# A change to a kernel

A Trainium2 kernel in raw Bass. Each change is traced through the code before it is run; then its result is given, and at the end why.

## The inputs

From the reference program:

~~~python
kernel_name = 'mk_flamingo_gated_d4_seqx_r8_42c45b'
~~~

The reference program's inputs, by name, type and shape:

~~~text
x: float32 [32, 128, 128]
ctx_1024: float32 [32, 128, 128]
mask_Bx1x1xS2_ik0: int32 [32, 1, 1, 128]
mask_1x1xSxS2_ff0: float32 [1, 1, 128, 128]
g_xattn: float32 [4]
g_ffn: float32 [4]
L0_xattn_Wq: float32 [128, 128]
L0_xattn_bq: float32 [128]
L0_xattn_Wk: float32 [128, 128]
L0_xattn_bk: float32 [128]
L0_xattn_Wv: float32 [128, 128]
L0_xattn_bv: float32 [128]
L0_xattn_Wo: float32 [128, 128]
L0_xattn_bo: float32 [128]
L0_ffn_router_w: float32 [8, 128]
L0_ffn_router_b: float32 [8]
L0_ffn_expert_weights: float32 [8, 128, 128]
L1_xattn_w_q: float32 [1024, 128]
L1_xattn_w_k: float32 [1024, 128]
L1_xattn_w_v: float32 [1024, 128]
L1_xattn_w_o: float32 [128, 1024]
L1_ffn_Wr: float32 [128, 8]
L1_ffn_W1: float32 [8, 128, 512]
L1_ffn_b1: float32 [8, 512]
L1_ffn_W2: float32 [8, 512, 128]
L1_ffn_b2: float32 [8, 128]
L2_xattn_Wq: float32 [128, 128]
L2_xattn_bq: float32 [128]
L2_xattn_Wk: float32 [128, 128]
L2_xattn_bk: float32 [128]
L2_xattn_Wv: float32 [128, 128]
L2_xattn_bv: float32 [128]
L2_xattn_Wo: float32 [128, 128]
L2_xattn_bo: float32 [128]
L2_ffn_rW1: float32 [128, 256]
L2_ffn_rb1: float32 [256]
L2_ffn_rW2: float32 [256, 4]
L2_ffn_rb2: float32 [4]
L2_ffn_We1: float32 [4, 128, 512]
L2_ffn_be1: float32 [4, 512]
L2_ffn_We2: float32 [4, 512, 128]
L2_ffn_be2: float32 [4, 128]
L3_xattn_Wq: float32 [128, 128]
L3_xattn_bq: float32 [128]
L3_xattn_Wk: float32 [128, 128]
L3_xattn_bk: float32 [128]
L3_xattn_Wv: float32 [8, 8]
L3_xattn_bv: float32 [8]
L3_xattn_Wo: float32 [128, 8]
L3_xattn_bo: float32 [128]
L3_ffn_w1: float32 [512, 128]
L3_ffn_conv_w: float32 [512, 1, 3]
L3_ffn_conv_b: float32 [512]
L3_ffn_w2: float32 [128, 512]
~~~

## The kernel

This version passes the check below. Parts that the changes do not touch are left out, as marked.

~~~python
import numpy as np
import concourse.bass as bass
from concourse import mybir
from contextlib import ExitStack
F32 = mybir.dt.float32
BF16 = mybir.dt.bfloat16
I32 = mybir.dt.int32
ALU = mybir.AluOpType
ACT = mybir.ActivationFunctionType
X_AXIS = mybir.AxisListType.X
NB, S, D = 32, 128, 128
NP = NB // 2
P = 128
# ... lines 14 to 20 left out
def wait(eng, sem, value):
    if isinstance(value, int) and value <= 0:
        return
    eng.wait_ge(sem, value)
def walk(eng, body):
    for b in (-2, -1, 0, 1):
        body(b, b % 2, b, b // 2)
    with eng.Fori(1, NB // 2 - 1) as i:
        for u in range(2):
            body(i * 2 + u, u, None, i)
    for b in (NB - 2, NB - 1):
        body(b, b % 2, b, b // 2)
def pairs(eng, body, n=NB):
    for b in (0, 1):
        body(b, b, 0)
    with eng.Fori(1, n // 2) as i:
        for u in range(2):
            body(i * 2 + u, u, i)
def ahead(eng, first, second, n=NB, lead=1):
# ... lines 40 to 52 left out
def inside(fixed, low, high=NB - 1):
    return fixed is None or low <= fixed <= high
class Chain:
    def __init__(self, eng, sem):
        self.eng, self.sem, self.count = eng, sem, 0
    def __call__(self, ins):
        self.count += 1
        ins.then_inc(self.sem, 1)
        self.eng.wait_ge(self.sem, self.count)
def cols(t, b, n):
    return t[:, bass.ds(b * n, n)]
class Loads:
    def __init__(self, nc, name):
        self.sem, self.total = nc.alloc_semaphore(f"loaded_{name}"), 0
# ... lines 67 to 70 left out
    st.small = {}
# ... lines 72 to 74 left out
        st.small[layer] = dict(w_q=tile("w_q", [P, D]), w_k=tile("w_k", [P, D]), w_v=tile("w_v", [P, D]),
                               w_o=tile("w_o", [P, D]),
                               b_q=tile("b_q", [P, 1]), b_k=tile("b_k", [P, 1]), b_v=tile("b_v", [P, D]),
                               b_o=tile("b_o", [P, D]))
    st.linear = dict(w_e=sb("w_e_f0", [P, 8, D]), w_r=sb("w_r_f0", [P, 8]), b_r=sb("b_r_f0", [P, 8]))
    st.wide = dict(w_q=sb("w_q_1", [P, H * DKW]), w_k=sb("w_k_1", [P, H * DKW]), w_v=sb("w_v_1", [P, H * DKW]),
                   w_o=sb("w_o_1", [P, H // 2, D]))
    st.capacity = dict(w_r=sb("w_r_f1", [P, 8]), b1=sb("b1_f1", [P, 8, 4]), b2=sb("b2_f1", [P, 8]))
    st.gelu = dict(r_w1=sb("r_w1_f2", [P, 2 * D]), r_w2=sb("r_w2_f2", [P, 2, 4]), r_b1=sb("r_b1_f2", [P, 2]),
                   r_b2=sb("r_b2_f2", [P, 4]), w1=sb("w1_f2", [P, 4, 512]), w2=sb("w2_f2", [P, 4, 4, D]),
                   b1=sb("b1_f2", [P, 16]), b2=sb("b2_f2", [P, 4 * D]))
    st.conv = dict(w1=sb("w1_f3", [P, 512]), w2=sb("w2_f3", [P, 512]), taps=sb("taps_f3", [P, 3, 512]),
                   conv_b=sb("conv_b_f3", [P, 512]),
                   w_tap=sb("w_tap_f3", [P, 3, 512]), w2_int=sb("w2_int_f3", [P, 4, D], BF16),
                   bias3=sb("bias3_f3", [P, 512], BF16), out_scale=sb("out_scale_f3", [P, 1]))
    st.loads = {n: Loads(nc, n) for n in ("attn0", "linear", "wide", "capacity", "attn2", "gelu", "attn3", "conv")}
# ... lines 91 to 142 left out
        def sem(n):
            return nc.alloc_semaphore(n)
        x_in, g_in, zeroed, consts = [sem(f"x_in{c}") for c in range(4)], sem("g_in"), sem("zeroed"), sem("consts")
        w_zero, swapped = sem("w_zero"), sem("swapped")
        block = ctx.enter_context(nc.Block())
        chunk = NB // 4
        @block.sync
        def _(sp):
            for c in range(4):
                sp.dma_start(st.x[:, c * chunk * D:(c + 1) * chunk * D].rearrange("p (b d) -> p b d", d=D),
                             arg["x"][c * chunk:(c + 1) * chunk].rearrange("b p d -> p b d")).then_inc(x_in[c], 16)
            sp.wait_ge(w_zero, 1)
            load_small(st, arg, sp, 0)
            load_linear(st, arg, sp)
# ... lines 157 to 195 left out
        def _(act):
            act.dma_start(st.gates[:, 0:4], arg["g_xattn"].partition_broadcast(P)).then_inc(g_in, 16)
            act.dma_start(st.gates[:, 4:8], arg["g_ffn"].partition_broadcast(P)).then_inc(g_in, 16)
            act.wait_ge(g_in, 32)
            nc.scalar.activation(st.tanh_g[:, :], st.gates[:, :], ACT.Tanh)
        @block.vector
        def _(dve):
            dve.wait_ge(consts, 1)
            nc.vector.tensor_copy(st.identb[:, :], st.ident[:, :])
            for c in range(4):
                dve.wait_ge(x_in[c], 16)
                for b in range(c * chunk, (c + 1) * chunk):
                    nc.vector.bn_stats(cols(st.stats, b, 6), cols(st.x, b, D))
            nc.vector.tensor_reduce(st.hmask4[:, :], st.hmask[:, :].rearrange("p (g j) -> p j g", j=4), axis=X_AXIS, op=ALU.add)
            nc.vector.tensor_reduce(st.ident32[:, :], st.ident[:, :].rearrange("p (g t) -> p t g", t=32), axis=X_AXIS, op=ALU.add)
def norm_scalars(nc, st, ctx, tag):
    chain, var_ready, std_ready, rstd_ready = (nc.alloc_semaphore(f"{n}_{tag}")
                                               for n in ("ln_chain", "ln_var", "ln_std", "ln_rstd"))
    s6 = st.stats[:, :].rearrange("p (b s) -> p b s", s=6)
    def on_vector(dve):
        link = Chain(dve, chain)
# ... lines 217 to 237 left out
def attention_small(nc, st, arg, layer, mask=None, select=False):
    GW = GB * S
    KV0, TQ0 = (4, NG) if select else (EARLY, 1)
    with ExitStack() as ctx:
        def sb(n, shape, dt=F32):
            return ctx.enter_context(nc.sbuf_tensor(f"{n}_{layer}", shape, dt))
        def ps(n, width, dt=F32):
            return ctx.enter_context(nc.psum_tensor(f"{n}_{layer}", [P, width], dt))
        def sem(n):
            return nc.alloc_semaphore(f"{n}_{layer}")
# ... lines 248 to 252 left out
        v_pad, spread, ones_pad, ones_b, own_rows = st.v_pad, st.spread, st.ones_pad, st.ones_b, st.own_rows
# ... lines 254 to 288 left out
        block = ctx.enter_context(nc.Block())
        gate = st.tanh_g[:, layer:layer + 1]
        scale = 1.0 / np.sqrt(float(DK))
        tiled = mask == "pairs"
        def real(b):
            return 0 <= b < NB
# ... lines 295 to 304 left out
        def _(sp):
            for c in range(NG):
                wait(sp, s["v_done"], c - 3)
                sp.dma_start(ctx_t[:, c % 4, :].rearrange("p (b k) -> p b k", b=GB),
                             arg["ctx_t"][c * GB:(c + 1) * GB].rearrange("b d k -> d b k")).then_inc(ctx_in[c % 4], 16)
# ... lines 310 to 345 left out
                p.tensor_copy(high, neg).then_inc(s["split"], 1)
                pool.wait_ge(s["split"], 3 * b + 1)
                p.tensor_tensor(left, neg, high, ALU.subtract).then_inc(s["split"], 1)
                pool.wait_ge(s["split"], 3 * b + 2)
                p.tensor_copy(mid, left).then_inc(s["split"], 1)
# ... lines 351 to 505 left out
            def project_out(b):
                if not real(b):
                    return
                pe.wait_ge(s["heads_ready"], b + 1)
                nc.tensor.matmul(heads[b % 2][:, 0:D], heads_t[:, b % 2, :], w_o[:, :], start=True, stop=True) \
                    .then_inc(s["y_done"], 1)
# ... lines 512 to 578 left out
            def exponents(b, pair):
                if not real(b):
                    return
                act.wait_ge(s["st_done"], 2 * b + pair + 1)
                wait(act, s["sums_done"], b - 1)
                bias = {"bias": key_cols[:, b:b + 1]} if mask == "keys" else {}
                nc.scalar.activation(probs[:, b % 2, pair, :], turned[:, :], ACT.Exp, **bias).then_inc(s["exp_done"], 1)
# ... lines 586 to 600 left out
        def _(dve):
# ... lines 602 to 604 left out
            def normalise(c):
                wait(dve, s["xt_done"], c - 1)
                for u in range(GB):
                    b = c * GB + u
                    last = v.tensor_scalar(xn[:, c % 2, u * D:(u + 1) * D], cols(st.x, b, D), cols(st.mean, b, 1),
                                           cols(st.rstd, b, 1), ALU.subtract, ALU.mult)
                last.then_inc(s["xn_done"], 1)
# ... lines 612 to 653 left out
            def add_result(b):
# ... lines 655 to 658 left out
                xb = cols(st.x, b, D)
# ... lines 660 to 678 left out
class Feed:
    def __init__(self, nc, st, ctx, tag, banks):
        self.nc, self.st, self.banks = nc, st, banks
        self.xn = ctx.enter_context(nc.sbuf_tensor(f"xn_{tag}", [P, 2, 2 * D], F32))
        self.xn_t = ctx.enter_context(nc.sbuf_tensor(f"xn_t_{tag}", [P, 2, 2 * S], F32))
        self.xn_done, self.xt_done, self.xnt_done = (
            nc.alloc_semaphore(f"{n}_{tag}") for n in ("xn_done", "xt_done", "xnt_done"))
# ... lines 686 to 688 left out
    def normalise(self, p, r):
        st = self.st
        for u in range(2):
            last = self.nc.vector.tensor_scalar(
                self.xn[:, r, u * D:(u + 1) * D], st.x[:, bass.ds(p * 2 * D + u * D, D)],
                st.mean[:, bass.ds(p * 2 + u, 1)], st.rstd[:, bass.ds(p * 2 + u, 1)], ALU.subtract, ALU.mult)
        return last
# ... lines 696 to 702 left out
    def scalar(self, act, p, r, base, out=None):
# ... lines 704 to 709 left out
        def sb(n, width):
            return ctx.enter_context(nc.sbuf_tensor(f"{n}_{tag}", [P, width], F32))
# ... lines 712 to 757 left out
def linear_experts(nc, st, arg):
    E, EPS = 8, 1e-10
    with ExitStack() as ctx:
        def sb(n, shape, dt=F32):
            return ctx.enter_context(nc.sbuf_tensor(f"{n}_f0", shape, dt))
        def ps(n):
            return ctx.enter_context(nc.psum_tensor(f"{n}_f0", [P, 512], F32))
        def sem(n):
            return nc.alloc_semaphore(f"{n}_f0")
# ... lines 767 to 769 left out
        bank = [ps(f"bank{i}") for i in range(8)]
        xt_ps, xt_ps2, logits = bank[0], bank[1], bank[2]
        direct = [[bank[4], bank[5]], [bank[0], bank[1]]]
        scaled = [[bank[6], bank[7]], [bank[2], bank[3]]]
        const, logit_done, direct_done, scaled_done, z_done, x_done, weights_done, chain = (
# ... lines 775 to 780 left out
        block = ctx.enter_context(nc.Block())
# ... lines 782 to 785 left out
        def _(sp):
            load_later_stages(st, arg, sp)
        @block.gpsimd
        def _(pool):
            router.pool(pool).then_inc(const, 1)
            def fold(p, r, half):
# ... lines 792 to 799 left out
                for u in range(2):
                    pool.wait_ge(folded[u], p * 2 + 2)
                    pool.wait_ge(summed[u], p * 4 + 4)
                    xb = st.x[:, bass.ds(p * 2 * D + u * D, D)]
# ... lines 804 to 835 left out
        def _(act):
# ... lines 837 to 840 left out
            def weigh(p, r, half):
                for u in range(2):
                    act.wait_ge(scaled_done, p * 2 + (u + 1))
                    wait(act, x_done, p * 2 + (u - 3))
                    for e in range(4):
                        last = nc.scalar.activation(z[:, r, u, e * D:(e + 1) * D], scaled[r][u][:, e * D:(e + 1) * D], ACT.Copy,
                                                    scale=weight_of(p, u, 4 + e))
# ... lines 848 to 850 left out
        def _(dve):
# ... lines 852 to 874 left out
            def add_experts(p, r, half):
                for e in range(4):
                    for u in range(2):
# ... lines 878 to 881 left out
                        xb = st.x[:, bass.ds(p * 2 * D + u * D, D)]
# ... lines 883 to 892 left out
def capacity_experts(nc, st, arg):
    E, HID, CAP = 8, 512, int(S / 8 * 1.25)
    WR = 4
    EC, HC, NS = E * CAP, HID // P, NB * CAP
    HALF = NS // 2
    with ExitStack() as ctx:
        def sb(n, shape, dt=F32):
            return ctx.enter_context(nc.sbuf_tensor(f"{n}_f1", shape, dt))
        def ps(n):
            return ctx.enter_context(nc.psum_tensor(f"{n}_f1", [P, 512], F32))
        def sem(n):
            return nc.alloc_semaphore(f"{n}_f1")
# ... lines 905 to 914 left out
        xt_ps, logits = ps("xt_ps"), ps("logits")
        bank = [ps(f"bank{i}") for i in range(6)]
# ... lines 917 to 924 left out
        block = ctx.enter_context(nc.Block())
        w1_d, w2_d = arg["L1_ffn_W1"], arg["L1_ffn_W2"]
        @block.sync
        def _(sp):
            for e in range(E):
                wait(sp, y_done, 2 * (e - WR + 1))
                sp.dma_start(w1[:, e % WR, :], w1_d[e]).then_inc(w_sem[e % WR], 16)
                sp.dma_start(w2[:, e % WR, :, :], w2_d[e].rearrange("(c p) d -> p c d", p=P)).then_inc(w_sem[e % WR], 16)
        @block.gpsimd
        def _(pool):
            for c in range(CAP):
                nc.gpsimd.memset(iota[:, c:c + 1], float(c))
            router.pool(pool).then_inc(const, 1)
            def pair_copy(p, r, half):
                wait(pool, row_done, p - 1)
                nc.gpsimd.tensor_copy(y_pair[:, r, :], y_slots[:, bass.ds(p * 2, 2), :, :].rearrange("p u e c -> p (u e c)")) \
                    .then_inc(yb_done, 1)
            pool.wait_ge(y_copied, 2 * E)
            pairs(pool, pair_copy, NP)
# ... lines 944 to 1009 left out
        def _(act):
# ... lines 1011 to 1024 left out
            for e in range(E):
                wait(act, y_done, 2 * (e - 1))
                for c in range(HC):
                    for h in range(2):
                        act.wait_ge(h_done, k + 1)
                        nc.scalar.activation(hidden[:, e % 2, c, h * HALF:(h + 1) * HALF], bank[k % 4][:, 0:HALF], ACT.Relu,
                                             bias=b1[:, e, c:c + 1]).then_inc(h_copied, 1)
                        k += 1
            def row_copy(p, r, half):
                act.wait_ge(row_done, p + 1)
                wait(act, out_done, p - 1)
                for u in range(2):
                    nc.scalar.activation(y_rows[:, r, u, :, :].rearrange("p a d -> p (a d)"), bank[2 * r + u][0:EC // 2, 0:2 * P],
                                         ACT.Copy)
                    nc.scalar.activation(scatter[:, r, u, :, :].rearrange("p a d -> p (a d)"),
                                         bank[2 * r + u][0:EC // 2, 2 * P:4 * P], ACT.Copy).then_inc(row_copied, 1)
            pairs(act, row_copy, NP)
        @block.vector
        def _(dve):
# ... lines 1044 to 1047 left out
            dve.wait_ge(const, 1)
            dve.wait_ge(st.loads["capacity"].sem, st.loads["capacity"].total)
            dve.wait_ge(logit_done, NP)
            router.vector(dve, link, logits, None)
            dve.sem_inc(count_done, 1)
# ... lines 1053 to 1064 left out
            def gather_feed(p, r, half):
                wait(dve, xs_done, p - 1)
                feed.normalise(p, r).then_inc(feed.xn_done, 1)
                selection(p, r).then_inc(sel_done, 1)
            dve.wait_ge(feed.xt_done, NP)
            pairs(dve, gather_feed, NP)
            for e in range(E):
                for h in range(2):
                    dve.wait_ge(y_done, 2 * e + h + 1)
                    v.tensor_scalar(y_slots[:, h * NB // 2:(h + 1) * NB // 2, e, :],
                                    bank[4 + h][:, 0:HALF].rearrange("p (b c) -> p b c", c=CAP), b2[:, e:e + 1], None,
                                    ALU.add).then_inc(y_copied, 1)
            def gated_selection(p, r):
# ... lines 1078 to 1080 left out
                v.tensor_tensor(select_g[:, r, :].rearrange("p (e c) -> p e c", c=CAP),
                                select[:, r, :].rearrange("p (e c) -> p e c", c=CAP),
                                cols(gate, p, 2 * E).unsqueeze(2).to_broadcast([P, 2 * E, CAP]), ALU.mult).then_inc(selg_done, 1)
            def residual(p, r):
                dve.wait_ge(out_done, p + 1)
                xp = cols(st.x, p, 2 * D)
                v.tensor_tensor(xp, bank[4 + r][:, 0:2 * D], xp, ALU.add).then_inc(x_scaled, 1)
                dve.wait_ge(x_scaled, p + 1)
                for u in range(2):
                    v.bn_stats(st.stats[:, bass.ds(p * 12 + u * 6, 6)], st.x[:, bass.ds(p * 2 * D + u * D, D)])
# ... lines 1091 to 1097 stand in the diff
        st.conv[n] for n in "w1 w2 taps conv_b w_tap w2_int bias3 out_scale".split())
    part = sb("part", [P, HID], BF16)
    w_sum, w_mean, w_inv = sb("w_sum", [P, 2]), sb("w_mean", [P, 2]), sb("w_inv", [P, 2])
    sums, tot_done = nc.alloc_semaphore("sums_cw"), nc.alloc_semaphore("tot_done_cw")
    def tensor(pe):
        pe.wait_ge(sums, 1)
        nc.tensor.matmul(tot[:, 0:2], st.ones[:, :], w_sum[:, :], start=True, stop=True).then_inc(tot_done, 1)
    def vector(dve, link):
        v = nc.vector
        dve.wait_ge(st.loads["conv"].sem, st.loads["conv"].total)
        link(v.tensor_reduce(w_sum[:, 0:1], w1[:, :], axis=X_AXIS, op=ALU.add, apply_absolute_value=True))
        link(v.tensor_reduce(w_sum[:, 1:2], w2[:, :], axis=X_AXIS, op=ALU.add, apply_absolute_value=True))
        dve.sem_inc(sums, 1)
        dve.wait_ge(tot_done, 1)
        link(v.tensor_scalar(w_mean[:, :], tot[:, 0:2], 1.0 / (HID * D), 1e-5, ALU.mult, ALU.max))
        link(v.reciprocal(w_inv[:, :], w_mean[:, :]))
        for k, w in enumerate((w1, w2)):
            link(v.tensor_scalar(w[:, :], w[:, :], w_inv[:, k:k + 1], MAGIC, ALU.mult, ALU.add))
            link(v.tensor_scalar(w[:, :], w[:, :], MAGIC - 1.0, MAGIC + 1.0, ALU.max, ALU.min))
# ... lines 1117 to 1123 stand in the diff
            if k == 0:
                link(v.tensor_scalar(bias3[:, :], part[:, :], row, None, ALU.mult))
            else:
                link(v.scalar_tensor_tensor(out=bias3[:, :], in0=part[:, :], scalar=row, in1=bias3[:, :],
                                            op0=ALU.mult, op1=ALU.add))
            link(v.tensor_tensor(conv_b[:, :], conv_b[:, :], part[:, :], ALU.subtract))
    return tensor, vector
def gelu_experts(nc, st, arg):
    E, HID, BLK = 4, 512, 4
    HC, NBLK, BT = HID // P, NB // 4, 4 * S
    with ExitStack() as ctx:
        def sb(n, shape, dt=F32):
            return ctx.enter_context(nc.sbuf_tensor(f"{n}_f2", shape, dt))
        def ps(n):
            return ctx.enter_context(nc.psum_tensor(f"{n}_f2", [P, 512], F32))
        def sem(n):
            return nc.alloc_semaphore(f"{n}_f2")
        r_w1, r_w2, r_b1, r_b2, w1, w2, b1, b2 = (st.gelu[n] for n in "r_w1 r_w2 r_b1 r_b2 w1 w2 b1 b2".split())
        loaded, n_loaded = st.loads["gelu"].sem, st.loads["gelu"].total
        xn_all = sb("xn_all", [P, NB * S])
# ... lines 1144 to 1146 left out
        xt_ps, logits = ps("xt_ps"), ps("logits")
        hb = [ps(f"hb{i}") for i in range(4)]
        yb = [ps("yb0"), ps("yb1")]
        (const, xn_copied, r_done, r_gelu, logit_done, h_done, h_gelu, y_done, y_biased, x_sem, chain) = (
            sem(n) for n in "const xn_copied r_done r_gelu logit_done h_done h_gelu y_done y_biased x_sem chain".split())
# ... lines 1152 to 1155 left out
        block = ctx.enter_context(nc.Block())
        @block.gpsimd
        def _(pool):
            router.pool(pool).then_inc(const, 1)
# ... lines 1160 to 1218 left out
        def _(act):
# ... lines 1220 to 1234 left out
            def gelu(k):
                for e in range(E):
                    m = k * E + e
                    wait(act, y_done, m - 1)
                    for c in range(HC):
                        act.wait_ge(h_done, m * HC + (c + 1))
# ... lines 1241 to 1246 left out
        def _(dve):
# ... lines 1248 to 1252 left out
            dve.wait_ge(const, 1)
# ... lines 1254 to 1258 left out
            def add_block(k):
                for e in range(E):
                    m = k * E + e
                    dve.wait_ge(y_done, m + 1)
                    wait(dve, x_sem, m * BLK - BLK)
                    v.tensor_tensor(y_sum[:, e % 2, :].rearrange("p (j d) -> p j d", d=D),
                                    yb[e % 2][:, :].rearrange("p (j d) -> p j d", d=D),
                                    b2[:, e * D:(e + 1) * D].unsqueeze(1).to_broadcast([P, BLK, D]), ALU.add).then_inc(y_biased, 1)
                    dve.wait_ge(y_biased, m + 1)
                    if not (isinstance(m, int) and m == 0):
                        dve.wait_ge(x_sem, m * BLK)
                    for j in range(BLK):
                        xb = st.x[:, bass.ds(k * BT + j * D, D)]
                        v.scalar_tensor_tensor(out=xb, in0=y_sum[:, e % 2, j * D:(j + 1) * D],
                                               scalar=weight[:, bass.ds(k * BLK * E + (j * E + e), 1)], in1=xb,
                                               op0=ALU.mult, op1=ALU.add).then_inc(x_sem, 1)
                dve.wait_ge(x_sem, k * E * BLK + E * BLK)
                for j in range(BLK):
                    v.bn_stats(st.stats[:, bass.ds(k * BLK * 6 + j * 6, 6)], st.x[:, bass.ds(k * BT + j * D, D)])
# ... lines 1278 to 1288 stand in the diff
        def sem(n):
            return nc.alloc_semaphore(f"{n}_f3")
# ... lines 1291 to 1297 stand in the diff
        xq_t = sb("xq_t", [P, 2, S + 2])
        act_h = sb("act_h", [P, 2, HID])
        hmax, hscale, hout = sb("hmax", [P, 2]), sb("hscale", [P, 2]), sb("hout", [P, 2])
        h_round, h_int = sb("h_round", [P, 2, HID]), sb("h_int", [P, 2, HID], BF16)
        h_int_t = sb("h_int_t", [P, 2, HID], BF16)
        xt_ps = ps("xt_ps")
# ... lines 1304 to 1437 stand in the diff
    with ExitStack() as ctx:
        def sb(n, shape, dt=F32):
            return ctx.enter_context(nc.sbuf_tensor(f"{n}_{layer}", shape, dt))
        def ps(n, width):
            return ctx.enter_context(nc.psum_tensor(f"{n}_{layer}", [P, width], F32))
        def sem(n):
            return nc.alloc_semaphore(f"{n}_{layer}")
# ... lines 1445 to 1453 left out
        heads, y_ps = ps("heads", CH * S), ps("y_ps", CH * S)
        names = ("xn_done made_done act_kept dve_kept s_done max_done exp_done inv_done prob_done t_done pt_done pv_done "
                 "heads_done acc_done x_done").split()
        s = {n: sem(n) for n in names}
        ctx_in = [sem("ctx_in0"), sem("ctx_in1")]
        ln_vector, ln_scalar = norm_scalars(nc, st, ctx, layer)
        block = ctx.enter_context(nc.Block())
        gate = st.tanh_g[:, layer:layer + 1]
        scale = 1.0 / float(np.sqrt(DKW))
        order = [("x", 0), ("k", 0), ("k", 1), ("k", 2), ("k", 3), ("q", 0), ("q", 1), ("q", 2), ("q", 3),
# ... lines 1464 to 1467 left out
        def kept_count(f):
            group, place = divmod(f, NF)
            own = kept_by[place]
# ... lines 1471 to 1476 left out
        def await_kept(eng, f):
            if f >= 0:
                own, count = kept_count(f)
                eng.wait_ge(s[own + "_kept"], count)
        def real(n):
            return 0 <= n < NO
# ... lines 1483 to 1485 left out
        def _(sp):
            for group in range(NGR):
                if group >= 2:
                    sp.wait_ge(s["made_done"], place_of(group - 2, "v", 3) + 1)
                sp.dma_start(ctx_t[:, group % 2, :].rearrange("p (b k) -> p b k", b=2),
                             arg["ctx_t"][2 * group:2 * group + 2].rearrange("b d k -> d b k")).then_inc(ctx_in[group % 2], 16)
        @block.gpsimd
        def _(pool):
            for n in range(NO):
                for h in range(2):
                    pool.wait_ge(s["inv_done"], 2 * n + h + 1)
                    p4 = probs[:, n % 2, h, :].rearrange("p (c k) -> p c k", k=S)
                    nc.gpsimd.tensor_tensor(p4, p4, inverse[:, n % 2, CH * h:CH * h + CH].unsqueeze(2).to_broadcast([P, CH, S]),
                                            ALU.mult).then_inc(s["prob_done"], 1)
        @block.tensor
        def _(pe):
            pe.wait_ge(st.loads["wide"].sem, st.loads["wide"].total)
            def make(f):
# ... lines 1504 to 1520 left out
                else:
                    w, moving = (w_k, ctx_t) if kind == "k" else (w_q, xn_t)
                    for c in range(2):
                        first = (2 * part + c) * PAIR
# ... lines 1525 to 1547 left out
            def contexts(n):
# ... lines 1549 to 1554 left out
                for c in range(CH):
                    for h in range(2):
                        first = (2 * c + h) * DKW
# ... lines 1558 to 1560 left out
            def project_out(n):
# ... lines 1562 to 1565 left out
                if o == 0:
                    wait(pe, s["x_done"], b)
                for c in range(CH):
                    last = nc.tensor.matmul(y_ps[:, 0:D], heads_t[:, n % 2, c * S:(c + 1) * S], w_o[:, CH * o + c, :],
                                            start=(o == 0 and c == 0), stop=(o == OCT - 1 and c == CH - 1))
                last.then_inc(s["acc_done"], 1)
            def turn(n):
                if not real(n):
                    return
                pe.wait_ge(s["prob_done"], 2 * n + 2)
                for h in range(2):
                    for c in range(CH):
                        for r in range(2):
                            at = r * 512 + (CH * h + c) * DKW
                            last = nc.tensor.transpose(scores[n % 2][:, at:at + DKW], probs[rows(r), n % 2, h, c * S:(c + 1) * S],
                                                       st.ident[rows(r), rows(r)])
                last.then_inc(s["t_done"], 2)
            for n in range(-4, NO + 1):
                todo = fills(n)
                for f in todo[:2]:
                    make(f)
                score(n + 1)
                turn(n)
                contexts(n - 1)
                for f in todo[2:]:
                    make(f)
                project_out(n - 1)
        @block.scalar
        def _(act):
            ln_scalar(act)
            def keep(f):
                group, place = divmod(f, NF)
                kind, part = order[place]
                if kept_by[place] != "act":
                    return
                act.wait_ge(s["made_done"], f + 1)
                if kind == "x":
                    if group >= 2:
                        act.wait_ge(s["made_done"], place_of(group - 2, "q", 3) + 1)
                    last = nc.scalar.activation(xn_t[:, group % 2, :], made[f % 2][:, 0:2 * S], ACT.Copy)
                else:
                    wait(act, s["s_done"], 4 * (group - 1))
                    last = nc.scalar.activation(q_t[:, group % 2, 2 * part:2 * part + 2, :].rearrange("p c q -> p (c q)"),
                                                made[f % 2][:, :], ACT.Copy, scale=scale)
                last.then_inc(s["act_kept"], 1)
            def context_copy(n):
# ... lines 1612 to 1615 left out
                nc.scalar.activation(heads_t[:, n % 2, :], heads[:, :], ACT.Copy).then_inc(s["heads_done"], 1)
            def exponents(n, h):
                if not real(n):
# ... lines 1619 to 1621 left out
                for c in range(CH):
                    i = CH * h + c
                    last = nc.scalar.activation(probs[:, n % 2, h, c * S:(c + 1) * S],
                                                scores[n % 2][:, i * S:(i + 1) * S], ACT.Exp,
                                                bias=neg_max[:, n % 2, i:i + 1], accum_out=row_sum[:, n % 2, i:i + 1])
                last.then_inc(s["exp_done"], 1)
            for n in range(-4, NO + 1):
                todo = fills(n)
                for f in todo[:2]:
                    keep(f)
                context_copy(n - 1)
                exponents(n + 1, 0)
                for f in todo[2:]:
                    keep(f)
                exponents(n + 1, 1)
        @block.vector
        def _(dve):
            v = nc.vector
            ln_vector(dve)
            def normalise(group):
                if group >= NGR:
                    return
                if group >= 2:
                    dve.wait_ge(s["made_done"], place_of(group - 2, "x", 0) + 1)
                for u in range(2):
                    b = 2 * group + u
                    last = v.tensor_scalar(xn[:, group % 2, u * D:(u + 1) * D], cols(st.x, b, D), cols(st.mean, b, 1),
                                           cols(st.rstd, b, 1), ALU.subtract, ALU.mult)
                last.then_inc(s["xn_done"], 1)
# ... lines 1651 to 1670 left out
            def maximum(n):
# ... lines 1672 to 1675 left out
                v.tensor_reduce(neg_max[:, n % 2, :], scores[n % 2][:, :].rearrange("p (h k) -> p h k", k=S),
                                axis=X_AXIS, op=ALU.max, negate=True).then_inc(s["max_done"], 1)
# ... lines 1678 to 1684 left out
            def add_result(b):
                dve.wait_ge(s["acc_done"], OCT * (b + 1))
                xb = cols(st.x, b, D)
# ... lines 1688 to 1693 left out
            for n in range(-4, NO + 2):
                todo = fills(n)
# ... lines 1696 to 1712 left out
def query_selection(nc, st, ctx, b_q, squares, norm_ps, turned_ps, rank_ps, dropped):
    def sb(n, shape):
        return ctx.enter_context(nc.sbuf_tensor(f"{n}_sel", shape, F32))
# ... lines 1716 to 1720 left out
    q2_done, norm_done, norm_read, turned_in, turned_out, tie_done, rank_done, chosen, masked, chain = (
        nc.alloc_semaphore(f"{n}_sel") for n in
# ... lines 1723 to 1725 left out
    def norms(pe, c):
# ... lines 1727 to 1729 left out
        for u in range(GB):
            b = c * GB + u
            first = (7 - b % 8) * H
# ... lines 1733 to 1766 left out
    def vector(dve):
        v = nc.vector
        link = Chain(dve, chain)
# ... lines 1770 to 1790 left out
        def ranks(half):
# ... lines 1792 to 1794 left out
            v.tensor_scalar(dropped[:, 2 * half:2 * half + 2, :], above[:, :, :], -BIG, BIG, ALU.mult, ALU.add).then_inc(chosen, 1)
# ... lines 1796 to 1816 left out
def program(nc, arg, out, stages=8):
    st = Persistent()
    with ExitStack() as ctx:
        def sb(n, shape, dt=F32):
            return ctx.enter_context(nc.sbuf_tensor(n, shape, dt))
        st.x = sb("x_state", [P, NB * D])
        st.stats = sb("ln_stats", [P, NB * 6])
        st.mean, st.rstd = sb("ln_mean", [P, NB]), sb("ln_rstd", [P, NB])
        st.ln_tmp, st.ln_var = sb("ln_tmp", [P, NB]), sb("ln_var", [P, NB])
        st.ident, st.identb = sb("ident", [P, P]), sb("identb", [P, P], BF16)
        st.ones, st.tri = sb("ones", [P, P]), sb("tri", [P, P])
        st.row0, st.causal, st.causal_swapped = (sb(n, [P, P], BF16) for n in ("row0", "causal", "causal_swapped"))
        st.hmask, st.hmask4, st.ident32 = sb("hmask", [P, H]), sb("hmask4", [P, 4]), sb("ident32", [P, 32])
        st.gates, st.tanh_g = sb("gates", [P, 8]), sb("tanh_g", [P, 8])
        st.v_pad, st.ones_pad = sb("v_pad", [P, 2, QUADS * (4 * 32 + DK)]), sb("ones_pad", [P, 32 + 3 * DK])
        st.spread, st.ones_b = sb("spread", [P, 2, 4 * (S + 1)], BF16), sb("ones_b", [P, P], BF16)
        st.own_rows = sb("own_rows", [P, 8, P], BF16)
# ... lines 1834 to 1836 left out
        todo = [
            lambda: attention_small(nc, st, arg, 0, mask="keys"),
            lambda: linear_experts(nc, st, arg),
            lambda: attention_wide(nc, st, arg),
            lambda: capacity_experts(nc, st, arg),
# ... lines 1842 to 1853 stand in the diff
    with ExitStack() as ctx:
        stored = ctx.enter_context(nc.semaphore("stored"))
        block = ctx.enter_context(nc.Block())
        chunk = NB // 4
        @block.sync
        def _(sp):
            for c in range(4):
                sp.dma_start(out[c * chunk:(c + 1) * chunk].rearrange("b p d -> p b d"),
                             st.x[:, c * chunk * D:(c + 1) * chunk * D].rearrange("p (b d) -> p b d", d=D)).then_inc(stored, 16)
            sp.wait_ge(stored, 64)
# ... lines 1864 to 1884 left out
    arrays, arg = {}, {}
# ... lines 1886 to 1888 left out
        arg[name] = nc.dram_tensor(f"in_{name}_dram", a.shape, _mybir.dt.from_np(a.dtype), kind="ExternalInput").ap()
# ... lines 1890 to 1893 left out
~~~

## The check

Each version is built for the chip and then run in the instruction-level simulator with its race detector on. The run must end, and the outputs must be finite and agree with the reference within bounds. A version can fail by a data race, a semaphore race, a deadlock, NaN or inf, wrong values, a read of memory that it has not written, or a refusal by the build. The simulator fills memory that was never written with NaN and refuses most reads of bytes that still belong to an earlier tile.

## Change 1, to the kernel above

~~~diff
--- before.py
+++ after.py
@@ -1091,7 +1091,7 @@
             ahead(dve, gated_selection, residual, NP, lead=2)
 MAGIC = 1.5 * 2.0 ** 23
 def conv_weights(nc, st, ctx, tot):
-    HID, TOP = 512, 127.0
+    HID = 512
     def sb(n, shape, dt=F32):
         return ctx.enter_context(nc.sbuf_tensor(f"{n}_cw", shape, dt))
     w1, w2, taps, conv_b, w_tap, w2_int, bias3, out_scale = (
@@ -1117,7 +1117,7 @@
         link(v.tensor_scalar(w1[:, :], w1[:, :], MAGIC, w_mean[:, 0:1], ALU.subtract, ALU.mult))
         link(v.tensor_scalar(w2_int[:, :, :].rearrange("p c d -> p (c d)"), w2[:, :], MAGIC, None, ALU.subtract))
         link(v.tensor_tensor(w_tap[:, :, :], taps[:, :, :], w1[:, :].unsqueeze(1).to_broadcast([P, 3, HID]), ALU.mult))
-        link(v.tensor_scalar(out_scale[:, :], w_mean[:, 1:2], st.tanh_g[:, 7:8], 1.0 / TOP, ALU.mult, ALU.mult))
+        link(v.tensor_scalar(out_scale[:, :], w_mean[:, 1:2], st.tanh_g[:, 7:8], None, ALU.mult))
         for k in range(3):
             row = st.ident[:, k:k + 1]
             link(v.tensor_copy(part[:, :], conv_b[:, :]))
@@ -1278,11 +1278,12 @@
             add_block(0)
             with dve.Fori(1, NBLK) as k:
                 add_block(k)
-def quantised_conv(nc, st, arg):
+def quantised_conv(nc, st, arg, out):
     HID = 512
     HC = HID // P
     TOP, LOW = 127.0, -128.0
-    GROUP = 8
+    groups = [(0, 2), (2, 4)] + [(b, b + 4) for b in range(4, NB, 4)]
+    stores = [(b, b + 4) for b in range(0, NB - 4, 4)] + [(NB - 4, NB - 2), (NB - 2, NB - 1), (NB - 1, NB)]
     with ExitStack() as ctx:
         def sb(n, shape, dt=F32):
             return ctx.enter_context(nc.sbuf_tensor(f"{n}_f3", shape, dt))
@@ -1291,7 +1292,6 @@
         def ps(n, dt=F32):
             return ctx.enter_context(nc.psum_tensor(f"{n}_f3", [P, 2048 // (2 if dt == BF16 else 4)], dt))
         w_tap, w2_int, bias3, out_scale = (st.conv[n] for n in ("w_tap", "w2_int", "bias3", "out_scale"))
-        ones_b = sb("ones_b", [P, P], BF16)
         xn_all = sb("xn_all", [P, NB * D])
         amax, scale, inv = sb("amax", [P, NB]), sb("scale", [P, NB]), sb("inv", [P, NB])
         xq = sb("xq", [P, 2, D])
@@ -1304,134 +1304,168 @@
         conv = [ps("conv0"), ps("conv1")]
         ht_ps = [ps("ht_ps0", BF16), ps("ht_ps1", BF16)]
         y_ps = [ps("y_ps0"), ps("y_ps1")]
-        (const, xq_done, xt_done, xqt_done, conv_done, silu_done, hint_done, ht_done,
-         hintt_done, y_done, x_done, chain, loop_chain, row_chain, scaled, amax_done) = (
-            sem(n) for n in "const xq_done xt_done xqt_done conv_done silu_done hint_done "
-            "ht_done hintt_done y_done x_done chain loop_chain row_chain scaled amax_done".split())
+        (const, ln_ready, normed, amax_done, xq_done, xt_done, xqt_done, conv_done, silu_done, hround_done, hint_done, ht_done,
+         hintt_done, y_done, x_done, chain, row_chain, scaled, stored) = (
+            sem(n) for n in "const ln_ready normed amax_done xq_done xt_done xqt_done conv_done silu_done hround_done hint_done "
+            "ht_done hintt_done y_done x_done chain row_chain scaled stored".split())
         ln_vector, ln_scalar = norm_scalars(nc, st, ctx, "f3")
         block = ctx.enter_context(nc.Block())
+        def real(b):
+            return 0 <= b < NB
+        def normalise(eng, b):
+            return eng.tensor_scalar(cols(xn_all, b, D), cols(st.x, b, D), cols(st.mean, b, 1), cols(st.rstd, b, 1),
+                                     ALU.subtract, ALU.mult)
+        def quantise_rows(eng, link, first, end):
+            for b in range(first, end):
+                last = eng.tensor_scalar(cols(xn_all, b, D), cols(xn_all, b, D), cols(scale, b, 1), MAGIC, ALU.mult, ALU.add)
+            link(last)
+            own = xn_all[:, first * D:end * D]
+            link(eng.tensor_scalar(own, own, MAGIC + LOW, MAGIC + TOP, ALU.max, ALU.min))
+        def scale_back(eng, waiting, b):
+            wait(waiting, xt_done, b - 1)
+            eng.tensor_scalar(xq[:, b % 2, :], cols(xn_all, b, D), MAGIC, cols(inv, b, 1), ALU.subtract, ALU.mult) \
+                .then_inc(xq_done, 1)
+        @block.sync
+        def _(sp):
+            for first, end in stores:
+                sp.wait_ge(x_done, end)
+                sp.dma_start(out[first:end].rearrange("b p d -> p b d"),
+                             st.x[:, first * D:end * D].rearrange("p (b d) -> p b d", d=D)).then_inc(stored, 16)
+            sp.wait_ge(stored, 16 * len(stores))
         @block.gpsimd
         def _(pool):
-            nc.gpsimd.memset(xq_t[:, :, :], 0.0)
-            nc.gpsimd.memset(ones_b[:, :], 1.0).then_inc(const, 1)
-            p = nc.gpsimd
-            for c in range(NB // GROUP):
-                pool.wait_ge(amax_done, c + 1)
-                xg = xn_all[:, c * GROUP * D:(c + 1) * GROUP * D]
-                p.tensor_tensor(xg.rearrange("p (b d) -> p b d", d=D), xg.rearrange("p (b d) -> p b d", d=D),
-                                scale[:, c * GROUP:(c + 1) * GROUP].unsqueeze(2).to_broadcast([P, GROUP, D]), ALU.mult) \
-                    .then_inc(row_chain, 1)
-                pool.wait_ge(row_chain, 3 * c + 1)
-                p.tensor_scalar(xg, xg, MAGIC, MAGIC + LOW, ALU.add, ALU.max).then_inc(row_chain, 1)
-                pool.wait_ge(row_chain, 3 * c + 2)
-                p.tensor_scalar(xg, xg, MAGIC + TOP, MAGIC, ALU.min, ALU.subtract).then_inc(row_chain, 1)
-                pool.wait_ge(row_chain, 3 * c + 3)
-                def scale_back(b, r):
-                    wait(pool, xt_done, b - 1)
-                    p.tensor_tensor(xq[:, r, :], cols(xn_all, b, D), cols(inv, b, 1).to_broadcast([P, D]), ALU.mult) \
-                        .then_inc(xq_done, 1)
-                if c == 0:
-                    scale_back(0, 0)
-                    scale_back(1, 1)
-                with pool.Fori(c * GROUP // 2 + (c == 0), (c + 1) * GROUP // 2) as i:
-                    for u in range(2):
-                        scale_back(i * 2 + u, u)
+            nc.gpsimd.memset(xq_t[:, :, :], 0.0).then_inc(const, 1)
+            link = Chain(pool, row_chain)
+            pool.wait_ge(ln_ready, 1)
+            def rows_of(k):
+                first, end = groups[k]
+                for b in range(first, end):
+                    last = normalise(nc.gpsimd, b)
+                last.then_inc(normed, 1)
+            rows_of(1)
+            rows_of(2)
+            for k in range(1, len(groups)):
+                first, end = groups[k]
+                pool.wait_ge(amax_done, k)
+                quantise_rows(nc.gpsimd, link, first, end)
+                for b in range(first, end):
+                    scale_back(nc.gpsimd, pool, b)
+                if k + 2 < len(groups):
+                    rows_of(k + 2)
         @block.tensor
         def _(pe):
             pe.wait_ge(const, 1)
-            def body(b, r, fixed, half):
-                if inside(fixed, -2, NB - 3):
-                    pe.wait_ge(xq_done, b + 3)
-                    wait(pe, xqt_done, b + 2)
-                    nc.tensor.transpose(xt_ps[:, 0:S], xq[:, r, :], st.ident[:, :]).then_inc(xt_done, 1)
-                if inside(fixed, -1, NB - 2):
-                    pe.wait_ge(xqt_done, b + 2)
-                    wait(pe, silu_done, b)
-                    for k in range(3):
-                        nc.tensor.matmul(conv[1 - r][:, :], xq_t[:, 1 - r, k:k + S], w_tap[:, k, :], start=(k == 0), stop=False)
-                    nc.tensor.matmul(conv[1 - r][:, :], ones_b[:, :], bias3[:, :], start=False, stop=True) \
-                        .then_inc(conv_done, 1)
-                if inside(fixed, 1):
-                    project(b - 1, 1 - r)
-                if inside(fixed, 0):
-                    pe.wait_ge(hint_done, b + 1)
-                    wait(pe, hintt_done, b - 1)
-                    for c in range(HC):
-                        last = nc.tensor.transpose(ht_ps[r][:, c * S:(c + 1) * S], h_int[:, r, c * P:(c + 1) * P], st.identb[:, :])
-                    last.then_inc(ht_done, 1)
-            def project(b, r):
+            def turn_rows(b):
+                pe.wait_ge(xq_done, b + 1)
+                wait(pe, xqt_done, b - 1)
+                nc.tensor.transpose(xt_ps[:, b % 2 * S:(b % 2 + 1) * S], xq[:, b % 2, :], st.ident[:, :]).then_inc(xt_done, 1)
+            def convolve(b):
+                pe.wait_ge(xqt_done, b + 1)
+                wait(pe, silu_done, b - 1)
+                for k in range(3):
+                    nc.tensor.matmul(conv[b % 2][:, :], xq_t[:, b % 2, k:k + S], w_tap[:, k, :], start=(k == 0), stop=False)
+                nc.tensor.matmul(conv[b % 2][:, :], st.ones_b[:, :], bias3[:, :], start=False, stop=True).then_inc(conv_done, 1)
+            def project(b):
                 pe.wait_ge(hintt_done, b + 1)
                 wait(pe, x_done, b - 1)
                 for c in range(HC):
-                    last = nc.tensor.matmul(y_ps[r][:, 0:D], h_int_t[:, r, c * S:(c + 1) * S], w2_int[:, c, :],
+                    last = nc.tensor.matmul(y_ps[b % 2][:, 0:D], h_int_t[:, b % 2, c * S:(c + 1) * S], w2_int[:, c, :],
                                             start=(c == 0), stop=(c == HC - 1))
                 last.then_inc(y_done, 1)
-            walk(pe, body)
-            project(NB - 1, (NB - 1) % 2)
+            def turn_hidden(b):
+                pe.wait_ge(hint_done, b + 1)
+                wait(pe, hintt_done, b - 1)
+                for c in range(HC):
+                    last = nc.tensor.transpose(ht_ps[b % 2][:, c * S:(c + 1) * S], h_int[:, b % 2, c * P:(c + 1) * P], st.identb[:, :])
+                last.then_inc(ht_done, 1)
+            for b in range(-3, NB + 1):
+                if real(b + 3):
+                    turn_rows(b + 3)
+                if real(b + 2):
+                    convolve(b + 2)
+                if real(b - 1):
+                    project(b - 1)
+                if real(b):
+                    turn_hidden(b)
         @block.scalar
         def _(act):
             ln_scalar(act)
             act.wait_ge(const, 1)
-            def body(b, r, fixed, half):
-                if inside(fixed, -2, NB - 3):
-                    act.wait_ge(xt_done, b + 3)
-                    wait(act, conv_done, b + 1)
-                    nc.scalar.activation(xq_t[:, r, 1:S + 1], xt_ps[:, 0:S], ACT.Copy).then_inc(xqt_done, 1)
-                if inside(fixed, -1, NB - 2):
-                    act.wait_ge(conv_done, b + 2)
-                    wait(act, hint_done, b)
-                    nc.scalar.activation(act_h[:, 1 - r, :], conv[1 - r][:, :], ACT.Silu).then_inc(silu_done, 1)
-                if inside(fixed, 0):
-                    act.wait_ge(ht_done, b + 1)
-                    wait(act, y_done, b - 1)
-                    nc.scalar.activation(h_int_t[:, r, :], ht_ps[r][:, 0:HID], ACT.Copy).then_inc(hintt_done, 1)
-            walk(act, body)
+            def copy_rows(b):
+                act.wait_ge(xt_done, b + 1)
+                wait(act, conv_done, b - 1)
+                nc.scalar.activation(xq_t[:, b % 2, 1:S + 1], xt_ps[:, b % 2 * S:(b % 2 + 1) * S], ACT.Copy).then_inc(xqt_done, 1)
+            def silu(b):
+                act.wait_ge(conv_done, b + 1)
+                wait(act, hround_done, b - 1)
+                nc.scalar.activation(act_h[:, b % 2, :], conv[b % 2][:, :], ACT.Silu).then_inc(silu_done, 1)
+            def to_integers(b):
+                act.wait_ge(hround_done, b + 1)
+                wait(act, ht_done, b - 1)
+                nc.scalar.activation(h_int[:, b % 2, :], h_round[:, b % 2, :], ACT.Copy, bias=-MAGIC).then_inc(hint_done, 1)
+            def copy_hidden(b):
+                act.wait_ge(ht_done, b + 1)
+                wait(act, y_done, b - 1)
+                nc.scalar.activation(h_int_t[:, b % 2, :], ht_ps[b % 2][:, 0:HID], ACT.Copy).then_inc(hintt_done, 1)
+            for b in range(-3, NB):
+                if real(b + 3):
+                    copy_rows(b + 3)
+                if real(b + 2):
+                    silu(b + 2)
+                if real(b + 1):
+                    to_integers(b + 1)
+                if real(b):
+                    copy_hidden(b)
         @block.vector
         def _(dve):
             ln_vector(dve)
+            dve.sem_inc(ln_ready, 1)
             link = Chain(dve, chain)
             v = nc.vector
-            for c in range(NB // GROUP):
-                for b in range(GROUP * c, GROUP * (c + 1)):
-                    last = v.tensor_scalar(cols(xn_all, b, D), cols(st.x, b, D), cols(st.mean, b, 1), cols(st.rstd, b, 1),
-                                           ALU.subtract, ALU.mult)
-                link(last)
-                own = slice(c * GROUP, (c + 1) * GROUP)
-                link(v.tensor_reduce(amax[:, own], cols(xn_all, c, GROUP * D).rearrange("p (b d) -> p b d", d=D),
+            def scales(k):
+                own = slice(*groups[k])
+                link(v.tensor_reduce(amax[:, own], xn_all[:, own.start * D:own.stop * D].rearrange("p (b d) -> p b d", d=D),
                                      axis=X_AXIS, op=ALU.max, apply_absolute_value=True))
-                link(v.tensor_scalar(amax[:, own], amax[:, own], 1e-5, None, ALU.max))
-                v.tensor_scalar(inv[:, own], amax[:, own], 1.0 / TOP, None, ALU.mult)
-                link(v.reciprocal(scale[:, own], amax[:, own]))
-                link(v.tensor_scalar(scale[:, own], scale[:, own], TOP, None, ALU.mult))
-                dve.sem_inc(amax_done, 1)
-            def quantise(b, r):
-                base, n = b * 6, [0]
-                def step(ins):
-                    n[0] += 1
-                    ins.then_inc(loop_chain, 1)
-                    dve.wait_ge(loop_chain, base + n[0])
+                link(v.tensor_scalar(inv[:, own], amax[:, own], 1e-5, 1.0 / TOP, ALU.max, ALU.mult))
+                return v.reciprocal(scale[:, own], inv[:, own])
+            def scales_for_pool(k):
+                dve.wait_ge(normed, k)
+                scales(k).then_inc(amax_done, 1)
+            def quantise(b):
+                r = b % 2
                 dve.wait_ge(silu_done, b + 1)
-                step(v.tensor_reduce(hmax[:, r:r + 1], act_h[:, r, :], axis=X_AXIS, op=ALU.max, apply_absolute_value=True))
-                step(v.tensor_scalar(hmax[:, r:r + 1], hmax[:, r:r + 1], 1e-5, None, ALU.max))
-                step(v.reciprocal(hscale[:, r:r + 1], hmax[:, r:r + 1]))
-                step(v.tensor_scalar(hscale[:, r:r + 1], hscale[:, r:r + 1], TOP, None, ALU.mult))
-                step(v.tensor_scalar(h_round[:, r, :], act_h[:, r, :], hscale[:, r:r + 1], MAGIC, ALU.mult, ALU.add))
-                step(v.tensor_scalar(h_round[:, r, :], h_round[:, r, :], MAGIC + LOW, MAGIC + TOP, ALU.max, ALU.min))
-                wait(dve, ht_done, b - 1)
-                v.tensor_scalar(h_int[:, r, :], h_round[:, r, :], MAGIC, None, ALU.subtract).then_inc(hint_done, 1)
+                link(v.tensor_reduce(hmax[:, r:r + 1], act_h[:, r, :], axis=X_AXIS, op=ALU.max, apply_absolute_value=True))
+                link(v.tensor_scalar(hmax[:, r:r + 1], hmax[:, r:r + 1], 1e-5, 1.0 / TOP, ALU.max, ALU.mult))
+                link(v.reciprocal(hscale[:, r:r + 1], hmax[:, r:r + 1]))
+                wait(dve, hint_done, b - 1)
+                link(v.tensor_scalar(h_round[:, r, :], act_h[:, r, :], hscale[:, r:r + 1], MAGIC, ALU.mult, ALU.add))
+                v.tensor_scalar(h_round[:, r, :], h_round[:, r, :], MAGIC + LOW, MAGIC + TOP, ALU.max, ALU.min) \
+                    .then_inc(hround_done, 1)
+                wait(dve, x_done, b - 1)
                 v.tensor_scalar(hout[:, r:r + 1], hmax[:, r:r + 1], out_scale[:, 0:1], None, ALU.mult).then_inc(scaled, 1)
-            def residual(b, r):
+            def residual(b):
                 dve.wait_ge(y_done, b + 1)
                 dve.wait_ge(scaled, b + 1)
                 xb = cols(st.x, b, D)
-                v.scalar_tensor_tensor(out=xb, in0=y_ps[r][:, 0:D], scalar=hout[:, r:r + 1], in1=xb, op0=ALU.mult,
+                v.scalar_tensor_tensor(out=xb, in0=y_ps[b % 2][:, 0:D], scalar=hout[:, b % 2:b % 2 + 1], in1=xb, op0=ALU.mult,
                                        op1=ALU.add).then_inc(x_done, 1)
-            def batch(b, r, half):
-                quantise(b, r)
-                if not (isinstance(b, int) and b == 0):
-                    residual(b - 1, 1 - r)
-            pairs(dve, batch)
-            residual(NB - 1, 1)
+            for b in range(*groups[0]):
+                last = normalise(v, b)
+            link(last)
+            link(scales(0))
+            quantise_rows(v, link, *groups[0])
+            for b in range(*groups[0]):
+                scale_back(v, dve, b)
+            scales_for_pool(1)
+            scales_for_pool(2)
+            for b in range(-1, NB + 1):
+                if real(b + 1):
+                    quantise(b + 1)
+                if real(b - 1):
+                    residual(b - 1)
+                for k in range(3, len(groups)):
+                    if b == groups[k][0] - 7:
+                        scales_for_pool(k)
 def attention_wide(nc, st, arg):
     layer, PAIR, OCT = 1, 2 * DKW, 2
     NO, CH = NB * OCT, 4
@@ -1842,12 +1876,14 @@
             lambda: attention_small(nc, st, arg, 2, mask="pairs", select=True),
             lambda: gelu_experts(nc, st, arg),
             lambda: attention_small(nc, st, arg, 3),
-            lambda: quantised_conv(nc, st, arg),
+            lambda: quantised_conv(nc, st, arg, out),
         ]
-        for stage in (range(stages) if isinstance(stages, int) else stages):
+        order = range(stages) if isinstance(stages, int) else stages
+        for stage in order:
             with nc.cleanup_on_exit():
                 todo[stage]()
-        store(nc, st, out)
+        if order[-1] != len(todo) - 1:
+            store(nc, st, out)
 class Persistent:
     pass
 def store(nc, st, out):
~~~

### Trace

1. The diff, hunk by hunk.
   - `conv_weights`: `TOP` is dropped and `out_scale` loses its 1/127 factor.
   - `quantised_conv` header: takes `out`, and gains `groups` (0,2),(2,4),(4,8)...(28,32) and `stores`. `ones_b` gives way to `st.ones_b`.
   - Semaphores: `ln_ready`, `normed`, `hround_done`, `stored` are added and `loop_chain` is removed.
   - SP: a new block stores `st.x` pieces on `x_done`.
   - Pool: normalises and quantises groups 1 and up. DVE does group 0. Both increment `xq_done`.
   - PE: unrolled, with `xt_ps` used in two column halves of one bank.
   - ACT: unrolled, `copy_rows` reads the halves, and `to_integers` writes `h_int` with a Copy and a bias.
   - DVE: `quantise` now runs two images ahead of `residual`, with new waits on `hint_done` and `x_done`.
   - `program`: passes `out` and skips `store` when the last stage ran.

2. Scaling. Is 1/127 lost? `hmax` is now `max(.,1e-5) * 1/TOP`, so `reciprocal` gives 127/max. `hout = hmax * out_scale` carries the 1/127 once. `inv` and `scale` follow the same form. The arithmetic closes.

3. `to_integers`: `ACT.Copy, bias=-MAGIC` on `MAGIC + n`. The Trainium skill page on ScalarE gives one fp32 multiply-add for scale and bias, so n is exact, and |n| up to 128 fits bf16. The slot guards are `hround_done >= b+1` for the data and `ht_done >= b-1` for `h_int`. `h_round` is guarded by `hint_done >= b-1` on DVE. Closed.

4. `xq_done` has two incrementing engines. Can Pool's increment for image 2 meet PE's wait for image 1? Pool passes `amax_done >= 1` only after the reciprocal of `scales_for_pool(1)`. DVE issues that after `scale_back(0)` and `scale_back(1)`, and the skill calls the VectorE queue strict FIFO. A linked reduction with a completion wait also stands between them. The two DVE increments therefore come first. Pool's `scale_back(2)` also needs `xt_done >= 1`. Closed.

5. Pool data. `rows_of(1)` and `rows_of(2)` raise `normed` to 2. DVE waits `normed >= k`, reduces, and raises `amax_done` to k. Pool then quantises rows that each Q7 core wrote in its own partitions. `ln_ready` is a sequencer increment after `ln_vector`, whose last lines are left out. Whether a closing wait stands there is not visible.

6. Can Pool starve on `amax_done`? Group 3 starts at 8, so its `scales_for_pool` comes at DVE trip b = 1. It waits `normed >= 3`, which Pool gives after `scale_back(3)`, and that needs `xt_done >= 2`. PE supplies this at its second trip. Group 4 comes at b = 5 and needs `scale_back(7)`, so `xt_done >= 6`, which PE gives by image 5. This part holds no cycle by itself.

7. `xt_ps` halves. `turn_rows(b)` writes `xt_ps[:, b % 2 * S:...]` after `wait(pe, xqt_done, b - 1)`. For b = 1 the wait is 0 and is skipped. `copy_rows(0)` on ACT needs only `xt_done >= 1` and reads columns 0:128 of the same 2 KiB bank, while PE writes columns 128:256 once `xq_done >= 2`. Does another wait order them? `convolve(0)` waits `xqt_done >= 1`, but stands after `turn_rows(1)` on PE. Pool and DVE do not wait on `xqt_done`. The bytes are disjoint, but the PSUM page makes a collision a matter of bank and quadrant, not of address. The old wait, `b + 2` for image b+2, kept every earlier copy finished. This is an unordered pair on one bank, and a collision arises when the two overlap in time.

8. PE, ACT and DVE in the first trips. PE: trip -3 does `turn_rows(0)`; -2 does `turn_rows(1)`, `convolve(0)`; -1 does `turn_rows(2)`, `convolve(1)`; 0 does `turn_rows(3)`, `convolve(2)` (`silu_done >= 1`), `turn_hidden(0)`; 1 does `turn_rows(4)`, `convolve(3)`, `project(0)`, `turn_hidden(1)`. ACT: `silu(2)` needs `hround_done >= 1`, given by `quantise(0)`. These progress as long as DVE does.

9. DVE. The loop is `for b in range(-1, NB + 1)`, with `quantise(b + 1)` first and `residual(b - 1)` second. In `quantise(b)` the wait is `wait(dve, x_done, b - 1)`, before the write of `hout[:, r:r+1]`.
   - Trip b = -1: `quantise(0)` has value -1, so no wait. There is no residual.
   - Trip b = 0: `quantise(1)` has value 0, so no wait. `real(-1)` is false, so no residual.
   - Trip b = 1: `quantise(2)` has value 1, so DVE waits `x_done >= 1`. `residual(0)` is the next call in this same trip.
   
   Who else raises `x_done`? Only `residual`'s `.then_inc(x_done, 1)` appears among the printed increments, and the whole function body stands in the diff apart from tile declarations. It is a fresh semaphore of this stage, at 0.

10. Could the wait be passed some other way? `wait` skips only integers <= 0, and 1 is not skipped. The DVE sequencer takes its stream in order, so `residual(0)` behind the wait is never issued. SP sits at `x_done >= 4`. PE's `project(2)` would want `x_done >= 1` as well, and it too is unmet. The guard mirrors a true hazard: `quantise(2)` would overwrite `hout[:, 0:1]` before `residual(0)` reads it, because images 0, 1 and 2 are live in two slots. The middle trip has the same shape: at b = 10, `quantise(11)` wants 10 while only residuals 0..8 stand before it.

11. Remaining places. The stores end at 4,...,28,30,31,32. `stored` is waited only at its total, 16 * 10, so partial counts do no harm. `range(8)[-1]` is 7, so `store` is skipped correctly. `st.ones_b` is a [P, P] BF16 tile. Its fill is in left-out lines, and `attention_small` already names it as an operand.

12. Weighing. Step 7 leaves an unordered PE write and ACT read in one bank at images 0 and 1. It is earlier in time, but depends on overlap and on how disjoint columns are judged. Step 9 stops DVE at image 2 on every schedule: it waits for an increment that its own later instruction makes. The certain fault ranks first, so the forecast is a hang in the last stage, with the bank conflict as the alternative.

Verdict before the run: it deadlocks (chance of passing: 2 in 100).

### Result

The version failed with a data race.

~~~text
PsumBankConflict: PSUM bank conflict (core 0): Activation READ(xt_ps_f3) and the earlier PE WRITE(xt_ps_f3) both use PSUM bank 0, partitions 0-31, and nothing orders them: the earlier instruction is PE instruction #10380 and engine Activation is only synchronized with PE instructions through #10379.
Prior Instruction I-23659 :  PE Matmult wait:S[xq_done_f3]>=2 out=[dt.float32@xt_ps_f3_set+128:[[512, 128], [1, 128]]] in=[dt.float32@ident_set:[[128, 128], [1, 128]], dt.float32@xq_f3_set+128:[[256, 128], [1, 128]]] start_tensor_calc=True stop_tensor_calc=True is_transpose=True tile_size=(128, 128) tile_position=(0, 0)  update:S[xt_done_f3]++1
Current Instruction I-24326 : ACT Activation wait:S[xt_done_f3]>=1 out=[dt.float32@xq_t_f3_set+1:[[260, 128], [1, 128]]] in=[dt.float32@xt_ps_f3_set:[[512, 128], [1, 128]], 0, 1, 0] func=ActivationFunctionType.Copy  update:S[xqt_done_f3]++1
~~~

## Trying a fix

Step 7 found it: PE #10380 is `turn_rows(1)`, writing `xt_ps_f3+128` after `xq_done_f3>=2`; ACT's `copy_rows(0)` knows only `xt_done_f3>=1`, PE #10379. Image b must await b copies. Step 9's wait on `x_done` also deadlocks; a third `hout` slot cures it and keeps the lead.

~~~diff
--- before.py
+++ after.py
@@ -1298,5 +1298,5 @@
         xq_t = sb("xq_t", [P, 2, S + 2])
         act_h = sb("act_h", [P, 2, HID])
-        hmax, hscale, hout = sb("hmax", [P, 2]), sb("hscale", [P, 2]), sb("hout", [P, 2])
+        hmax, hscale, hout = sb("hmax", [P, 2]), sb("hscale", [P, 2]), sb("hout", [P, 3])
         h_round, h_int = sb("h_round", [P, 2, HID]), sb("h_int", [P, 2, HID], BF16)
         h_int_t = sb("h_int_t", [P, 2, HID], BF16)
@@ -1358,5 +1358,5 @@
             def turn_rows(b):
                 pe.wait_ge(xq_done, b + 1)
-                wait(pe, xqt_done, b - 1)
+                wait(pe, xqt_done, b)
                 nc.tensor.transpose(xt_ps[:, b % 2 * S:(b % 2 + 1) * S], xq[:, b % 2, :], st.ident[:, :]).then_inc(xt_done, 1)
             def convolve(b):
@@ -1442,11 +1442,11 @@
                 v.tensor_scalar(h_round[:, r, :], h_round[:, r, :], MAGIC + LOW, MAGIC + TOP, ALU.max, ALU.min) \
                     .then_inc(hround_done, 1)
-                wait(dve, x_done, b - 1)
-                v.tensor_scalar(hout[:, r:r + 1], hmax[:, r:r + 1], out_scale[:, 0:1], None, ALU.mult).then_inc(scaled, 1)
+                wait(dve, x_done, b - 2)
+                v.tensor_scalar(hout[:, b % 3:b % 3 + 1], hmax[:, r:r + 1], out_scale[:, 0:1], None, ALU.mult).then_inc(scaled, 1)
             def residual(b):
                 dve.wait_ge(y_done, b + 1)
                 dve.wait_ge(scaled, b + 1)
                 xb = cols(st.x, b, D)
-                v.scalar_tensor_tensor(out=xb, in0=y_ps[b % 2][:, 0:D], scalar=hout[:, b % 2:b % 2 + 1], in1=xb, op0=ALU.mult,
+                v.scalar_tensor_tensor(out=xb, in0=y_ps[b % 2][:, 0:D], scalar=hout[:, b % 3:b % 3 + 1], in1=xb, op0=ALU.mult,
                                        op1=ALU.add).then_inc(x_done, 1)
             for b in range(*groups[0]):
~~~

`turn_rows(b)` now follows `copy_rows(b - 1)`, which ACT reaches without needing `turn_rows(b)`, so the bank has one user and no cycle forms. `quantise(b)` waits for `residual(b - 3)`, issued one trip earlier on DVE, before reusing a slot of three. The tile grows by four bytes per partition, and this stage dropped its own `ones_b`. The left-out end of `ln_vector`, read by Pool behind `ln_ready`, remains the main risk. Chance of passing: 86 in 100.

The patched version passed the check.

The run confirms that the two patches together pass; the patched version was not run on a chip. The `xt_ps` wait cures the fault: every transpose now follows the previous copy. It gives up the overlap of `turn_rows(b)` with `copy_rows(b - 1)` that the column halves were meant to allow. The `hout` hunk keeps DVE's lead of two images, but no run tested it alone, so the hang it cures is read from the code and shown by no run.

## Why change 1 failed

What decides the case is bank and 32-partition quadrant, not bytes. The message applies that rule, and the Trainium skill's PSUM page states it. Before the change PE waited for `xqt_done` equal to the image number, so each transpose followed every earlier copy.

The second fault's rule: a wait must not stand ahead of the only instruction, in the same engine's stream, that can satisfy it. With a lead of two images, three images are live, so `hout` needs at least three slots and its wait may ask at most for `b - 2`.

A chip can be harmed: the PSUM page measures `PSUM_COLLISION` and wrong read data for a TensorE write overlapping a ScalarE read of one bank and quadrant, disjoint columns included. This kernel was not run on a chip.

The trace in hindsight. Step 12 went wrong. Step 7 had the pair, but step 12 called it dependent on "overlap and on how disjoint columns are judged" and ranked the hang of step 9 first. It took a chip collision's dependence on timing for the detector's rule. Step 7 had already shown that no wait connects the two instructions, so an ordering checker objects whether or not they overlap. It had also cited the bank and quadrant rule, which settles disjoint columns. The pair belongs to images 0 and 1, whereas DVE stops only in `quantise(2)`, after `silu_done >= 3`, so the conflict is met first.

The hang of step 9 follows from the code but was not run. The patched version does not have it. It waits for `b - 2` and keeps `hout` in three slots, so `quantise(2)` has value 0 and skips the wait, and `quantise(3)` wants 1 in trip 2, after `residual(0)` in trip 1.

To carry over. When pipeline slots share a PSUM bank, even in disjoint columns, check that waits order every access of one engine against every access of another engine to the same bank and quadrant; here that is the next image's write against the current image's read. When two faults are found, rank an unordered pair by whether any wait connects it and by the image at which it is met, not by whether a chip would happen to overlap it.
